# A change to a kernel

A Trainium2 kernel in raw Bass. Each change is traced through the code before it is run; then its result is given, and at the end why.

## The inputs

The reference program's inputs, by name, type and shape:

~~~text
x: float32 [3125, 256]
src: int32 [50000]
dst: int32 [50000]
edge_attr_16: float32 [50000, 16]
edge_type_3: int32 [50000]
node_type_6: int32 [3125]
L0_gnn_Wk: float32 [6, 256, 256]
L0_gnn_bk: float32 [6, 256]
L0_gnn_Wq: float32 [6, 256, 256]
L0_gnn_bq: float32 [6, 256]
L0_gnn_Wv: float32 [6, 256, 256]
L0_gnn_bv: float32 [6, 256]
L0_gnn_relation_pri: float32 [3, 8]
L0_gnn_Wa: float32 [3, 32, 32]
L0_gnn_Wm: float32 [3, 32, 32]
L0_gnn_ln_g: float32 [256]
L0_gnn_ln_b: float32 [256]
L0_mix_Wqkv: float32 [768, 256]
L0_mix_ln1_g: float32 [256]
L0_mix_ln1_b: float32 [256]
L0_mix_W1: float32 [256, 256]
L0_mix_b1: float32 [256]
L0_mix_W2: float32 [256, 256]
L0_mix_b2: float32 [256]
L0_mix_ln2_g: float32 [256]
L0_mix_ln2_b: float32 [256]
L0_ffn_attention_mask: float32 [8, 1, 1, 128]
L0_ffn_wr: float32 [256, 1]
L0_ffn_br: float32 [1]
L0_ffn_w1: float32 [256, 1024]
L0_ffn_b1: float32 [1024]
L0_ffn_w2: float32 [1024, 256]
L0_ffn_b2: float32 [256]
~~~

## The kernel

This version passes the check below. Parts that the changes do not touch are left out, as marked.

~~~python
from contextlib import ExitStack
import numpy as np
import concourse.bass as bass
import concourse.mybir as mybir
F32 = mybir.dt.float32
I32 = mybir.dt.int32
BF16 = mybir.dt.bfloat16
ALU = mybir.AluOpType
ACT = mybir.ActivationFunctionType
AX = mybir.AxisListType.X
ds = bass.ds
P = 128
N, D = 3125, 256
C = D // P
H, DK = 8, 32
NTY, ETY = 6, 3
TH = ETY * H
NT = -(-N // P)
NP = NT * P
LAST = N - (NT - 1) * P
# ... lines 21 to 25 left out
ET = NB * BT
NG = ET // EG
NHG = 2 * NG
# ... lines 29 to 32 left out
WN = 21
KW = WN * ETY
NPASS = -(-N // (2 * WN))
ERAW = -(-ET // P)
UN, CG = 6, 3
# ... lines 38 to 41 left out
SELECT_STEPS = 1 + C + 1 + 4
NU = -(-NG // UN)
# ... lines 44 to 53 stand in the diff
KSEL = max(1, int(0.5 * N)) - 1
EPS_LN, EPS_ATTN = 1e-5, 1e-6
BIG = -3.0e38
EMPTY = -1.0e30
BITS, ROUNDS = 4, 8
GT, NQ, COUNT_AT = 2, 2, 28
# ... lines 60 to 62 left out
def build(nc, a, out):
# ... lines 64 to 67 left out
    xn_d = scratch("xn_scratch", (NP, D))
    mix_d = scratch("mix_scratch", (NP, D))
    agg_d = scratch("agg_scratch", (AR, D))
# ... lines 71 to 74 left out
    with ExitStack() as ctx:
# ... lines 76 to 82 left out
            def take(self, *shape):
                n = int(np.prod(shape))
                v = self.t[:, self.at:self.at + n]
                self.at += n
                assert self.at <= self.size, self.at
                if len(shape) == 2:
                    return v.rearrange("p (a b) -> p a b", b=shape[1])
                if len(shape) == 3:
                    return v.rearrange("p (a b c) -> p a b c", b=shape[1], c=shape[2])
                if len(shape) == 4:
                    return v.rearrange("p (a b c d) -> p a b c d", b=shape[1], c=shape[2], d=shape[3])
                return v
        ident = sb("ident", [P, P])
        identb = sb("identb", [P, P], BF16)
        ones = sb("ones", [P, P])
# ... lines 98 to 101 left out
        vecs = {n: sb("v_" + n, [P, D]) for n in vec_names}
# ... lines 103 to 122 left out
        bad = sb("bad", [P, 2])
# ... lines 124 to 127 left out
        tail_i = sb("tail_i", [P, 2], I32)
        node_i3 = sb("node_i3", [P, NT], I32)
        step_f = sb("step_f", [P, NHG])
        big = Arena("big", NG * C * 2 * KW + RING_BIG * EG * 2 * D)
# ... lines 132 to 145 left out
        base0 = big.take(NHG)
# ... lines 147 to 267 left out
        node_f, last_f, cnt_f, is_head, no_row = (edge.take(NT) for _ in range(5))
        last_i, cnt_i = (edge.take(NT).bitcast(I32) for _ in range(2))
        junk = edge.take(NHG)
# ... lines 271 to 273 left out
        fw2 = big.take(FJ, D)
        stg = [big.take(C, ETY, UN * RW) for _ in range(2)]
        keep = big.take(2, UN // CG, D)
# ... lines 277 to 284 stand in the diff
        cols_c = big.take(C, NP)
        ga, xn = big.take(GR, D), big.take(GR, D)
# ... lines 287 to 295 stand in the diff
        flip_i, top_i, digit_i, theta_i = (big.take(1).bitcast(I32) for _ in range(4))
        reach = big.take(15, NT)
# ... lines 298 to 302 left out
        psum = ctx.enter_context(nc.psum_tensor("ps", [P, 8 * 512], F32))
        ps = [psum[:, i * 512:(i + 1) * 512] for i in range(8)]
        hslot = [psum[:, i * 1024:(i + 1) * 1024] for i in range(2)]
        stage_sems, stage_no, settled = [], [0], [None]
        def sem(name):
            stage_sems.append(nc.alloc_semaphore(name=f"s{stage_no[0]}_{name}"))
            return stage_sems[-1]
# ... lines 310 to 338 left out
        class Chain:
# ... lines 340 to 347 left out
            def due(self):
                self.eng.wait_ge(self.s, self.base + self.n)
# ... lines 350 to 353 left out
        def at_least(eng, event, count):
            if count > 0:
                eng.wait_ge(event, count)
# ... lines 357 to 388 left out
        xn_done, T_ps, cols_done, k_ps, min_done, exp_done, kf_done, acc_done = (
            sem(n) for n in ("xn", "xT_ps", "cols", "k_ps", "kmin", "kexp", "kf", "acc"))
# ... lines 391 to 405 left out
        with nc.Block() as block:
            @block.sync
            def _(sp):
# ... lines 409 to 420 left out
                sp.dma_start(rows[0:LAST, NT - 1, :], x_d[(NT - 1) * P:N, :]).then_inc(s_x, 16)
                full, per = (ERAW - 1) * P * P, ERAW - 1
                rest = (E - full) // P
                tail = E - full - rest * P
                for j, name in enumerate(("src", "dst", "edge_type_3")):
# ... lines 426 to 430 left out
                    sp.dma_start(raw[rest:rest + 1, j, per, 0:tail],
                                 flat_d[full + rest * P:E].rearrange("(r c) -> r c", r=1)).then_inc(s_edges, 16)
# ... lines 433 to 462 left out
                for t in range(ETY):
                    sp.dma_start(q_d[N:NP, t * D:(t + 1) * D], rows[LAST:P, NT - 1, :]).then_inc(s_padst, 16)
# ... lines 465 to 492 left out
            def _(pool):
# ... lines 494 to 502 left out
                c(pool.affine_select(out=ident[:, :], in_=ident[:, :], compare_op=ALU.not_equal, fill=1.0, base=0,
                                     pattern=[[-1, P]], channel_multiplier=1))
                c(pool.memset(tri, 1.0))
                c(pool.affine_select(out=tri, in_=tri, compare_op=ALU.is_ge, fill=0.0, base=-1,
                                     pattern=[[1, P]], channel_multiplier=-1))
# ... lines 508 to 515 left out
                c(pool.affine_select(out=valid[:, :], in_=valid[:, :], compare_op=ALU.is_ge, fill=0.0, base=E - 1,
                                     pattern=[[-P, ET]], channel_multiplier=-1))
                c(pool.memset(hmask, 1.0))
                for v, pat in ((hmask[:, 0:P].rearrange("p (g m) -> p g m", m=DK), [[-DK, 4], [0, DK]]),
                               (hmask[:, P:P + 4], [[-DK, 4]])):
                    c(pool.affine_select(out=v, in_=v, compare_op=ALU.is_ge, fill=0.0, base=0, pattern=pat,
                                         channel_multiplier=1))
                    c(pool.affine_select(out=v, in_=v, compare_op=ALU.is_ge, fill=0.0, base=DK - 1,
                                         pattern=[[-q[0], q[1]] for q in pat], channel_multiplier=-1))
# ... lines 525 to 527 left out
                def inverse_deviations(part):
                    first, end = PARTS[part], PARTS[part + 1]
                    pool.wait_ge(s_var, part + 1)
# ... lines 531 to 563 left out
                def store_kv(t):
# ... lines 565 to 567 left out
                    pool.indirect_dma_start(kv_d[:, :], where(t), tab_kv[:, t.k, :], None).then_inc(g_kvout[t.k], 16)
                def store_q(t):
# ... lines 570 to 572 left out
                    pool.indirect_dma_start(q_d[:, :], where(t), tab_q[:, t.k, :], None).then_inc(g_qout[t.k], 16)
# ... lines 574 to 581 left out
                def gained(t):
                    if t is None:
                        return
                    if t.t == 0:
                        pool.wait_ge(s_pri, 1)
                    seen(pool, m_xh, t)
                    seen(pool, m_c, t.at(-3))
                    pool.tensor_tensor(x1g[:, t.t % 3, :], xh[:, t.k, :], vecs["L0_mix_ln1_g"][:, :], ALU.mult).then_inc(m_xg, 1)
# ... lines 590 to 601 left out
            def _(act):
                def normalise(t):
# ... lines 604 to 607 left out
                    act.activation(rows[:, t, :], rows[:, t, :], ACT.Identity, bias=nmr_all[:, t:t + 1],
                                   scale=rstd_all[:, t:t + 1]).then_inc(xn_done, 1)
# ... lines 610 to 614 left out
                def front(t):
# ... lines 616 to 618 left out
                    act.activation(cols[:, :, t * P:(t + 1) * P], chunks(ps[t % 2][:, 0:D]), ACT.Copy).then_inc(cols_done, 1)
                front(0)
                for t in range(NT):
# ... lines 622 to 624 left out
                    act.activation(kmin[:, t % 2, :], ps[2 + t % 2][:, 0:D], ACT.Relu, scale=-1.0).then_inc(min_done, 1)
# ... lines 626 to 669 left out
                def centre(t):
# ... lines 671 to 675 left out
                    act.activation(xh[:, t.k, :], tx[:, t.k, :], ACT.Identity, bias=nmr[:, t.k:t.k + 1],
                                   scale=rss[:, t.k, 0:1]).then_inc(m_xh, 1)
                def elu(t):
# ... lines 679 to 682 left out
                    act.activation(qmin[:, t.k, :], ps[2][:, 0:D], ACT.Relu, scale=-1.0).then_inc(m_min, 1)
                    seen(act, m_kf, t.at(-2))
                    seen(act, m_min, t)
                    act.activation(qexp[:, t.k, :], qmin[:, t.k, :], ACT.Exp, scale=-1.0).then_inc(m_exp, 1)
# ... lines 687 to 714 left out
            def _(pe):
# ... lines 716 to 721 left out
                pe.matmul(ps[7][:, 256:256 + NTY * NT], ones[:, :], marked, start=True, stop=True).then_inc(s_tysum, 1)
# ... lines 723 to 748 left out
                for t in range(NT):
# ... lines 750 to 782 left out
                    if t == NT - 3:
                        pe.wait_ge(s_bad, 1)
                        pe.wait_ge(s_keys, 3)
                        pe.matmul(ps[7][:, 0:1], ones[:, :], bad[:, 0:1], start=True, stop=True).then_inc(s_badall, 1)
# ... lines 787 to 911 left out
            def _(dve):
# ... lines 913 to 923 left out
                v3 = "p (y t) -> p y t"
# ... lines 925 to 939 left out
                def front(part):
                    dve.wait_ge(s_rstd, part + 1)
                    for t in range(PARTS[part], PARTS[part + 1]):
                        dve.tensor_scalar(rows[:, t, :], rows[:, t, :], mv_all[:, t, 0:1], rstd_all[:, t:t + 1],
                                          ALU.subtract, ALU.mult).then_inc(xn_done, 1)
# ... lines 945 to 993 left out
                def distances():
                    c(dve.tensor_tensor(halves(rel), halves(dstf[:, :]),
                                        base0.rearrange("p (g k) -> p g k", k=1).to_broadcast([P, NHG, 2]), ALU.subtract))
                    c(dve.memset(next0, -BIG))
                    c(dve.tensor_tensor(next0[:, 0:NHG - 1], base0[:, 1:NHG], base0[:, 0:NHG - 1], ALU.subtract))
                def beyond():
                    c(dve.tensor_tensor(halves(past), halves(rel),
                                        next0.rearrange("p (g k) -> p g k", k=1).to_broadcast([P, NHG, 2]), ALU.is_gt))
                    c(dve.tensor_tensor(past, past, valid[:, :], ALU.mult))
                def outside():
# ... lines 1004 to 1009 stand in the diff
                    c(dve.tensor_scalar(pad_f, pad_f, float(NP + P), None, ALU.add))
# ... lines 1011 to 1013 left out
                    c(dve.scalar_tensor_tensor(slot_f, ps[4][:, 0:NS], float(P), slot_f, ALU.mult, ALU.add))
                    c(dve.tensor_tensor(slot_f, slot_f, empty_f, ALU.add))
                    c(dve.tensor_scalar(to_i, slot_f, float(-P), None, ALU.add))
# ... lines 1017 to 1021 left out
                    c(dve.tensor_tensor(vecs["L0_mix_ln2_b"][:, :], vecs["L0_mix_ln2_b"][:, :], vecs["L0_gnn_ln_b"][:, :],
                                        ALU.add))
# ... lines 1024 to 1166 left out
                    cm(dve.scalar_tensor_tensor(x2m[:, t.k, :], x2m[:, t.k, :], mvs[:, 2 + t.k, 0:1], vecs["L0_mix_ln2_g"][:, :],
                                                ALU.subtract, ALU.mult))
                    seen(dve, m_xin, t, 16)
                    cm(dve.tensor_tensor(xr[:, t.k, :], xr[:, t.k, :], vecs["L0_mix_ln2_b"][:, :], ALU.add))
# ... lines 1171 to 1188 left out
            ab, oh, oc, qd, pr, sc, ms, yd, ye, ud, ue = (sem(n) for n in (
# ... lines 1190 to 1259 left out
            def _(pool):
                def rows_of(g):
                    s = g % RING
                    at_least(pool, yd, g - RING + 1)
                    for k in range(EG):
# ... lines 1265 to 1271 stand in the diff
                rows_of(1)
                pool.wait_ge(s_end, 2)
                pool.iota(iota_mi, pattern=[[1, 64]], base=0, channel_multiplier=0).then_inc(s_ni, 1)
# ... lines 1275 to 1281 left out
                for ch in range(C):
                    v = selT[:, ch, :, :].rearrange("p t (g d) -> p t g d", d=DK)
                    c(pool.affine_select(out=v, in_=v, compare_op=ALU.not_equal, fill=1.0, base=-4 * ch,
                                         pattern=[[-H, ETY], [-1, 4], [0, DK]], channel_multiplier=1))
                c(pool.memset(sel96, 0.0))
                for q in range(4):
                    c(pool.affine_select(out=sel96, in_=sel96, compare_op=ALU.not_equal, fill=1.0, base=-TH * q,
                                         pattern=[[-1, TH]], channel_multiplier=1))
                assert c.n == SELECT_STEPS
                n = passes_of(pool)
                with pool.If(n > 1):
                    pool.wait_ge(fb_a, 1)
                    pool.iota(base_i[:, :], pattern=[[WN, NHG]], base=0, channel_multiplier=0)
                    pool.iota(fb_acc.bitcast(I32).rearrange("p a b -> p (a b)")[:, 0:KW + 1], pattern=[[1, KW + 1]], base=0,
                              channel_multiplier=0).then_inc(fb_v3, 1)
                    with pool.Fori(0, NB) as b:
# ... lines 1298 to 1304 left out
                        for k in range(BT):
                            pool.indirect_dma_start(kv[:, k // EG, k % EG, :], None, kv_d[0:N, :],
                                                    bass.IndirectOffsetOnAxis(ap=fb_idx[:, k:k + 1], axis=0)
                                                    ).then_inc(fb_b, 16)
# ... lines 1309 to 1315 stand in the diff
                def distances(g):
                    if not in_range(g):
# ... lines 1318 to 1320 left out
                    at_least(act, oh, g)
# ... lines 1322 to 1324 left out
                    act.activation(ohT[:, g % 2, :], dist, ACT.Relu, bias=ones[:, 0:1], scale=-1.0).then_inc(oh, 1)
                def onehots(g):
# ... lines 1327 to 1339 left out
                    act.activation(oneh[:, g % RING, :, :].rearrange("p k m -> p (k m)"), gap.rearrange("p a m -> p (a m)"),
                                   ACT.Relu, bias=ones[:, 0:1], scale=-1.0).then_inc(oc, 1)
# ... lines 1342 to 1348 left out
                def keep_rows(g):
# ... lines 1350 to 1355 left out
                    act.activation(rows_of_sums(g), sums_of(g), ACT.Copy).then_inc(ye, 1)
                def keep_sums(g):
# ... lines 1358 to 1360 left out
                    act.activation(ustore[:, g, :, :].rearrange("p c (g k) -> p c g k", g=2),
                                   sums_of(g).rearrange("p (c g k) -> p c g k", c=C, g=2)[:, :, :, 0:KW], ACT.Copy
                                   ).then_inc(ue, 1)
# ... lines 1364 to 1386 left out
                def spread_factors(k, ch):
                    act.wait_ge(mB, NB + C * (k - 1) + ch + 1)
                    act.activation(fsp[:, ch, :, :].rearrange("p t (b u) -> p (t b) u", u=2),
                                   fac_ps[ch].rearrange("p (a u) -> p a u", u=1).to_broadcast([P, ETY * NB, 2]),
                                   ACT.Copy).then_inc(s_zk, 1)
# ... lines 1392 to 1395 left out
                act.activation(zsb[0:4 * TH, :], z_ps, ACT.Copy).then_inc(s_zk, 1)
# ... lines 1397 to 1420 left out
            def _(pe):
# ... lines 1422 to 1471 left out
                def spread_maxima(b):
# ... lines 1473 to 1475 left out
                    at_least(pe, sbt, b)
                    pe.matmul(mB_ps, mall[0:TH, b:b + 1].to_broadcast([TH, P]), ident[0:TH, 0:TH],
                              start=True, stop=True).then_inc(mB, 1)
                def turn_bases(k):
                    pe.wait_ge(s_ed, 1 + k)
# ... lines 1481 to 1487 stand in the diff
                for b in range(-1, NB - 1):
                    if b == SEARCH_AT - 2:
# ... lines 1490 to 1531 left out
                with pe.If(n > 1):
# ... lines 1533 to 1538 left out
                    pe.matmul(ps[1][0:TH, 160:161], fb_m, ones[:, 0:1], start=True, stop=True).then_inc(fb_o, 1)
# ... lines 1540 to 1554 left out
            def _(dve):
# ... lines 1556 to 1595 left out
                def subtract(b):
# ... lines 1597 to 1653 left out
                def node_rows(chain, part):
                    if part == 0:
# ... lines 1656 to 1658 left out
                        chain(dve.tensor_copy(cnt_f, cnt_i))
                        chain(dve.tensor_copy(last_f, last_i))
                    elif part == 1:
                        chain(dve.tensor_tensor(last_f, node_f, last_f, ALU.subtract))
                        chain(dve.tensor_scalar(is_head, last_f, 0.0, None, ALU.is_equal))
                        chain(dve.tensor_scalar(no_row, cnt_f, 0.0, None, ALU.is_equal))
# ... lines 1665 to 1678 stand in the diff
                    elif step == 2:
                        tail_rows(chain)
# ... lines 1681 to 1734 left out
                with dve.If(n > 1):
                    dve.wait_ge(s_zk, 1 + C)
                    dve.wait_ge(ue, NG)
# ... lines 1738 to 1762 left out
                    dve.tensor_tensor(fb_s3, fb_s3, mB_ps.rearrange("p (e j) -> p e j", e=1).to_broadcast([P, ET, TH]),
                                      ALU.subtract).then_inc(fb_f1, 1)
# ... lines 1765 to 1821 left out
            s_zrow, s_zst = sem("zero_row"), sem("zero_row_stored")
            sc_first, sc_second, ck_ps, ck_kept = (sem(n) for n in (
                "scaled_first", "scaled_second", "rows_ps", "rows_kept"))
# ... lines 1825 to 1830 stand in the diff
                "xf", "row", "gate"))
            x3_T, x3_Tc, h_ps, hd, y_in, y_ok, out_ok, out_st = (sem(n) for n in (
                "xf_turned", "xf_copied", "h_ps", "h", "y_ps", "y", "out", "out_stored"))
            s_const3, s_cnt, s_tot, s_eq, s_eqsum, vsel = (sem(n) for n in (
                "select_constants", "counted", "counts_summed", "equals_marked", "equals_summed", "select_step"))
# ... lines 1836 to 1840 left out
            def chunks_through(k):
                return min(NCK, (k + 1) * (UN // CG))
            def scale(eng, k, ch):
                n, g0 = unit_groups(k), k * UN
                return eng.tensor_tensor(stg[k % 2][:, ch, :, 0:n * RW].rearrange("p t (g m) -> p t g m", g=n),
                                         ustore[:, g0:g0 + n, ch, :].rearrange("p g (m t) -> p t g m", t=ETY),
                                         fsp[:, ch, :, g0:g0 + n].rearrange("p t (g m) -> p t g m", m=1)
                                         .to_broadcast([P, ETY, n, RW]), ALU.mult)
# ... lines 1849 to 1868 left out
            def _(sp):
                sp.wait_ge(s_fresh, 1)
                sp.wait_ge(s_zrow, 1)
                sp.wait_ge(ue, NG)
                def load_part(i):
                    if i < len(MIX_PARTS):
                        t, n = MIX_PARTS[i]
                        sp.dma_start(rows[:, t:t + n, :], mix_d[t * P:(t + n) * P, :].rearrange("(t p) d -> p t d", p=P)
                                     ).then_inc(mix_in, 16)
                    elif i < len(MIX_PARTS) + C:
                        ch = i - len(MIX_PARTS)
                        sp.dma_start(fw1[:, ch, :], a["L0_ffn_w1"][ch * P:(ch + 1) * P, :]).then_inc(s_fw, 16)
                    elif i < len(MIX_PARTS) + C + 2:
                        j = (i - len(MIX_PARTS) - C) * FS
# ... lines 1883 to 1921 stand in the diff
                for t in range(NT):
                    n = P if t < NT - 1 else LAST
                    sp.wait_ge(out_ok, t + 1)
                    sp.dma_start(out[t * P:t * P + n, :], rows[0:n, t, :]).then_inc(out_st, 16)
                sp.wait_ge(out_st, 16 * NT)
            @block.gpsimd
# ... lines 1928 to 1960 stand in the diff
                    if not 0 <= t < NT:
                        return
                    pool.wait_ge(ready, t + 1)
# ... lines 1964 to 1984 stand in the diff
            def _(act):
                act.wait_ge(s_fresh, 1)
                for ck in range(NCK):
                    k, n = ck // (UN // CG), chunk_groups(ck) * RW
# ... lines 1989 to 1996 stand in the diff
                def puts(first, last):
                    for t in range(first, last):
                        put(t)
                    return max(first, last)
                def gelu(p, q):
                    w = nodes_in(p)
                    at_least(act, y_in, period(p - 1)[0] if p else 0)
# ... lines 2004 to 2010 left out
                for p in range(NPER + 1):
                    if p == 1:
                        n = puts(n, turned(y_slot(0)))
                    if p < NPER:
# ... lines 2015 to 2025 stand in the diff
                    if ck < 3:
                        pe.wait_ge(ue, NG - 2 + ck)
                    at_least(pe, ck_kept, ck - 3)
                    for ch, scaled in enumerate((sc_first, sc_second)):
                        pe.wait_ge(scaled, k + 1)
                        for t in range(ETY):
# ... lines 2032 to 2050 stand in the diff
                    ins.then_inc(x3_T, 1)
                def turns(first, last):
# ... lines 2053 to 2055 left out
                def up(p, q):
# ... lines 2057 to 2060 left out
                    for j in range(FS):
                        f = q * FS + j
                        for ch in range(C):
                            ins = pe.matmul(hslot[q % 2][:, j * GT * P:j * GT * P + w], fw1[:, ch, f * P:(f + 1) * P],
                                            cols[:, ch, at:at + w], start=(ch == 0), stop=(ch == C - 1))
                    ins.then_inc(h_ps, 1)
                def down(t):
# ... lines 2068 to 2073 stand in the diff
                                        start=(f == 0), stop=(f == FJ - 1))
                    ins.then_inc(y_in, 1)
                def count(slot):
                    r = slot - COUNT_AT
                    if 0 <= r < ROUNDS:
                        pe.wait_ge(x3_Tc, NT)
                        pe.wait_ge(s_cnt, r + 1)
                        pe.matmul(ps[7][:, 0:15], ones[:, :], counts, start=True, stop=True).then_inc(s_tot, 1)
                    elif r == ROUNDS:
                        pe.wait_ge(s_eq, 1)
                        pe.matmul(ps[7][:, 0:2 * NT], ones[:, :], marks.rearrange("p a t -> p (a t)"), start=True, stop=True)
# ... lines 2085 to 2092 stand in the diff
                        for q in range(NQ):
                            up(p, q)
# ... lines 2095 to 2102 left out
            def _(dve):
                c = Chain(dve, vc)
# ... lines 2105 to 2118 stand in the diff
                                      chunks(vecs["L0_ffn_b2"][:, :]), ALU.add).then_inc(y_ok, 1)
                def with_mix_input(i):
                    k = i % GR
                    dve.wait_ge(ga_in[k], 16 * (i // GR + 1))
                    dve.wait_ge(xn_in[k], 16 * (i // GR + 1))
                    dve.tensor_tensor(ga[:, k, :], ga[:, k, :], xn[:, k, :], ALU.add).then_inc(ad, 1)
                def gnn_stats(i):
                    dve.wait_ge(ad, i + 1)
                    dve.bn_stats(sm3[:, i % 3, :], ga[:, i % GR, :]).then_inc(st3, 1)
                def gnn_var(i):
                    dve.wait_ge(st3, i + 1)
                    at_least(dve, r3, 2 * (i - 2))
                    dve.bn_aggr(mv3[:, i % 3, :], sm3[:, i % 3, :]).then_inc(v3, 1)
                def gained(i):
                    dve.wait_ge(v3, i + 1)
                    at_least(dve, rwd, i - 2)
                    dve.scalar_tensor_tensor(gb[:, i % 3, :], ga[:, i % GR, :], mv3[:, i % 3, 0:1], vecs["L0_gnn_ln_g"][:, :],
                                             ALU.subtract, ALU.mult).then_inc(g1, 1)
                def with_rows(i):
                    dve.wait_ge(r3, 2 * i + 2)
# ... lines 2139 to 2144 left out
                def ffn_var(i):
                    dve.wait_ge(st4, i + 1)
                    at_least(dve, r4, 2 * (i - 2))
                    dve.bn_aggr(mv4[:, i % 3, :], sm4[:, i % 3, :]).then_inc(v4, 1)
                def normed(i):
                    dve.wait_ge(r4, 2 * i + 2)
                    dve.wait_ge(v4, i + 1)
                    at_least(dve, x3_T, i - XR + 1)
                    at_least(dve, gt, i - XR + 1)
                    dve.tensor_scalar(x3[:, i % XR, :], gb[:, i % 3, :], mv4[:, i % 3, 0:1], rs4[:, i % 3, 0:1], ALU.subtract,
                                      ALU.mult).then_inc(x3d, 1)
# ... lines 2156 to 2158 left out
                def gate(i):
                    at_least(dve, gt, i)
                    dve.tensor_tensor_reduce(xo2, x3[:, i % XR, :], wr[:, :], 1.0, 0.0, ALU.mult, ALU.add,
                                             w_all[:, i:i + 1]).then_inc(gt, 1)
                def stats_of(i):
                    with_mix_input(i)
# ... lines 2165 to 2178 stand in the diff
                    ffn_stats(1)
                    with_rows(2)
# ... lines 2181 to 2187 left out
                def normalise_pair(a):
# ... lines 2189 to 2200 left out
                    ffn_var(b)
                    row_so_far(a - 1)
# ... lines 2203 to 2208 stand in the diff
                for i in range(3, NT, 2):
                    normalise_pair(i)
# ... lines 2211 to 2217 left out
                dve.wait_ge(s_const3, 1)
# ... lines 2219 to 2313 left out
~~~

## The check

Each version is built for the chip and then run in the instruction-level simulator with its race detector on. The run must end, and the outputs must be finite and agree with the reference within bounds. A version can fail by a data race, a semaphore race, a deadlock, NaN or inf, wrong values, a read of memory that it has not written, or a refusal by the build. The simulator fills memory that was never written with NaN and refuses most reads of bytes that still belong to an earlier tile.

## Change 1, to the kernel above

~~~diff
--- before.py
+++ after.py
@@ -44,10 +44,17 @@
 NCK = -(-NG // CG)
 RW = 2 * WN
 CR = CG * RW
-HW = NHG // 2
-HALF_AT = 8
-T_AT = 1 + NG * RW
-AR = T_AT + NHG
+HALF_AT = 5
+H_OF = (2 * (HALF_AT + 1) * UN, NHG - 2 * (HALF_AT + 1) * UN)
+H_AT = (0, H_OF[0])
+HW = max(H_OF)
+EARLY = 5
+EARLY_AT = HALF_AT + 3
+STATS_AT = 13
+T_AT = 1
+W_AT = T_AT + NHG
+W_HALF = W_AT + H_OF[0] * WN
+AR = W_AT + NHG * WN
 GR, XR = 8, 6
 F = 4 * D
 FJ = F // P
@@ -277,8 +284,8 @@
         fsp = big.take(C, ETY, NG)
         FSP_FREE = max(g for g in range(NG) if g % RING == (big.at - 1 - kv_at) // (EG * 2 * D)) + 1
         zrow = big.take(D)
-        same_h = [vecs[name][0:NHG // 2, 0:NHG] for name in ("L0_mix_ln1_g", "L0_mix_ln1_b")]
-        same_t = [vecs[name][0:NHG // 2, 0:NHG] for name in ("L0_mix_ln2_g", "L0_mix_ln2_b")]
+        same_h = [vecs[name][0:HW, 0:NHG] for name in ("L0_mix_ln1_g", "L0_mix_ln1_b")]
+        same_t = [vecs[name][0:HW, 0:NHG] for name in ("L0_mix_ln2_g", "L0_mix_ln2_b")]
         base_f = vecs["L0_mix_b2"][:, 0:NHG + 1]
         heads, tails, total = wqT, w1T, w2T
         big.reset()
@@ -287,9 +294,9 @@
         gb = big.take(3, D)
         x3 = big.take(XR, D)
         xo2 = big.take(D)
-        fh = big.take(2, FJ, GT * P)
         sm3, mv3, rs3 = big.take(3, 6), big.take(3, 2), big.take(3, 2)
         sm4, mv4, rs4 = big.take(3, 6), big.take(3, 2), big.take(3, 2)
+        fh = big.take(2, FJ, GT * P)
         tri3 = big.take(P)
         limit, room = big.take(1), big.take(1)
         digits_i, cand_i, bits_i = (big.take(15).bitcast(I32) for _ in range(3))
@@ -1004,6 +1011,8 @@
                     c(dve.tensor_tensor(rel, valid[:, :], inw, ALU.subtract))
                     c(dve.tensor_tensor(rel, rel, past, ALU.max))
                     c(dve.tensor_reduce(bad[:, 0:1], rel, AX, ALU.max))
+                    c(dve.scalar_tensor_tensor(bad[:, 0:1], base0[:, H_OF[0]:H_OF[0] + 1], float(EARLY * P), bad[:, 0:1],
+                                               ALU.is_lt, ALU.max))
                     dve.sem_inc(s_bad, 1)
                 def slots():
                     c(dve.tensor_scalar(pad_f, slot_j, float(P), iota_p[:, 0:1], ALU.mult, ALU.add))
@@ -1265,7 +1274,7 @@
                         e = EG * g + k
                         pool.indirect_dma_start(kv_slots[s][:, k, :], None, kv_d[0:N, :],
                                                 bass.IndirectOffsetOnAxis(ap=src_i[:, e:e + 1], axis=0)).then_inc(got[s], 16)
-                pool.iota(tail_i[:, :], pattern=[[HW * WN, 2]], base=1, channel_multiplier=WN)
+                pool.iota(tail_i[:, :], pattern=[[H_AT[1] * WN, 2]], base=W_AT, channel_multiplier=WN)
                 pool.iota(node_i3[:, :], pattern=[[P, NT]], base=0, channel_multiplier=1)
                 pool.wait_ge(s_end, 1)
                 rows_of(0)
@@ -1309,7 +1318,7 @@
                             pool.indirect_dma_start(fb_q[:, k, :], None, q_rows[0:N * ETY, :],
                                                     bass.IndirectOffsetOnAxis(ap=fb_idq[:, k:k + 1], axis=0)
                                                     ).then_inc(fb_b, 16)
-                    pool.iota(tail_i[:, :], pattern=[[HW * WN, 2]], base=1, channel_multiplier=WN)
+                    pool.iota(tail_i[:, :], pattern=[[H_AT[1] * WN, 2]], base=W_AT, channel_multiplier=WN)
                     pool.iota(node_i3[:, :], pattern=[[P, NT]], base=0, channel_multiplier=1).then_inc(fb_v3, 1)
             @block.scalar
             def _(act):
@@ -1481,7 +1490,7 @@
                     for part in range(2):
                         for o in range(2):
                             ins = pe.matmul(ps[0][0:HW, 2 * o + part:2 * o + part + 1],
-                                            base_f[0:1, part * HW + o:part * HW + o + HW], ones[0:1, 0:1], start=True, stop=True)
+                                            base_f[0:1, H_AT[part] + o:H_AT[part] + o + HW], ones[0:1, 0:1], start=True, stop=True)
                     ins.then_inc(s_baseT, 1)
                 pe.wait_ge(s_end, 2)
                 pe.wait_ge(s_ed, 1)
@@ -1665,14 +1674,14 @@
                         chain(dve.scalar_tensor_tensor(no_row, last_f, float(WN), no_row, ALU.is_ge, ALU.max))
                     elif part == 2:
                         chain(dve.scalar_tensor_tensor(last_f, cnt_f, float(WN), last_f, ALU.mult, ALU.add))
-                        chain(dve.scalar_tensor_tensor(cnt_f, cnt_f, float(T_AT + WN - 2), last_f, ALU.add, ALU.subtract))
+                        chain(dve.scalar_tensor_tensor(cnt_f, cnt_f, float(T_AT + WN - W_AT - 1), last_f, ALU.add, ALU.subtract))
                         chain(dve.tensor_tensor(cnt_f, cnt_f, is_head, ALU.mult))
                         chain(dve.tensor_tensor(last_f, last_f, cnt_f, ALU.add))
                     else:
-                        chain(dve.tensor_scalar(cnt_f, last_f, -1.0, float(WN - 1), ALU.mult, ALU.add))
+                        chain(dve.tensor_scalar(cnt_f, last_f, -1.0, float(WN - W_AT), ALU.mult, ALU.add))
                         chain(dve.tensor_tensor(cnt_f, cnt_f, no_row, ALU.mult))
                         chain(dve.tensor_tensor(last_f, last_f, cnt_f, ALU.add))
-                        chain(dve.tensor_scalar(node_i3[:, :], last_f, float(1 - WN), None, ALU.add))
+                        chain(dve.tensor_scalar(node_i3[:, :], last_f, float(W_AT - WN), None, ALU.add))
                 def search(chain, step, k):
                     if step in (0, 1):
                         shared_nodes(chain, step, k)
@@ -1825,6 +1834,7 @@
             ck_st, mix_in = pair("rows_stored"), sem("mix_in")
             s_fw, s_head, s_tails = sem("ffn_weights_in"), pair("heads_in"), pair("tails_in")
             s_total, s_totalk, s_totalst = pair("totals_ps"), pair("totals_kept"), sem("totals_stored")
+            s_earlyst = sem("early_totals_stored")
             ga_in, xn_in = ([sem(f"{n}{k}") for k in range(GR)] for n in ("agg_in", "xn_in"))
             ad, st3, v3, r3, g1, gs, st4, v4, r4, x3d, rwd, gt = (sem(n) for n in (
                 "with_xn", "gnn_stats", "gnn_var", "gnn_rstd", "gained", "summed", "ffn_stats", "ffn_var", "ffn_rstd",
@@ -1883,39 +1893,50 @@
                         sp.dma_start(fw2[:, j:j + FS, :], a["L0_ffn_w2"][j * P:(j + FS) * P, :].rearrange("(j p) d -> p j d", p=P)
                                      ).then_inc(s_fw, 16)
                 def load_heads(part):
-                    sp.dma_start(heads[0:HW, part, :],
-                                 agg_d[1 + part * HW * WN:1 + (part + 1) * HW * WN, :].rearrange("(p s) d -> p s d", s=WN)[:, 0, :]
+                    at = W_AT + H_AT[part] * WN
+                    sp.dma_start(heads[0:H_OF[part], part, :],
+                                 agg_d[at:at + H_OF[part] * WN, :].rearrange("(p s) d -> p s d", s=WN)[:, 0, :]
                                  ).then_inc(s_head[part], 16)
-                sp.dma_start(agg_d[0:1, :], zrow[0:1, :]).then_inc(s_zst, 16)
+                def store_totals(m, stored):
+                    sp.dma_start(agg_d[T_AT + H_AT[m]:T_AT + H_AT[m] + H_OF[m], :], total[0:H_OF[m], m, :]).then_inc(stored, 16)
+                def load_xn(t):
+                    at_least(sp, ad, t - GR + 1)
+                    sp.dma_start(xn[:, t % GR, :], xn_d[t * P:(t + 1) * P, :]).then_inc(xn_in[t % GR], 16)
+                sp.dma_start(agg_d[0:P, :], zrow).then_inc(s_zst, 16)
+                sp.dma_start(agg_d[P:W_AT, :], zrow[0:W_AT - P, :]).then_inc(s_zst, 16)
                 load_part(0)
+                load_part(1)
                 for k in range(NU):
                     sp.wait_ge(ck_kept, chunks_through(k))
                     ck0 = k * (UN // CG)
                     full = sum(1 for ck in range(ck0, chunks_through(k)) if chunk_groups(ck) == CG)
                     if full:
-                        sp.dma_start(agg_d[1 + ck0 * CR:1 + (ck0 + full) * CR, :].rearrange("(c p) d -> p c d", p=CR),
+                        sp.dma_start(agg_d[W_AT + ck0 * CR:W_AT + (ck0 + full) * CR, :].rearrange("(c p) d -> p c d", p=CR),
                                      keep[0:CR, k % 2, 0:full, :]).then_inc(ck_st[k % 2], 16)
                     else:
                         n = chunk_groups(ck0) * RW
-                        sp.dma_start(agg_d[1 + ck0 * CR:1 + ck0 * CR + n, :], keep[0:n, k % 2, 0, :]).then_inc(ck_st[k % 2], 16)
-                    load_part(k + 1)
-                    if k == HALF_AT + 2:
+                        sp.dma_start(agg_d[W_AT + ck0 * CR:W_AT + ck0 * CR + n, :], keep[0:n, k % 2, 0, :]).then_inc(ck_st[k % 2], 16)
+                    if k == HALF_AT + 1:
                         for i in range(2):
                             sp.wait_ge(ck_st[i], 16 * ((HALF_AT + 2 - i) // 2))
                         load_heads(0)
+                    load_part(k + 2)
+                    if k == EARLY_AT:
+                        sp.wait_ge(s_zst, 32)
+                        sp.wait_ge(s_totalk[0], 1)
+                        store_totals(0, s_earlyst)
+                        sp.wait_ge(sc_first, EARLY_AT)
+                        sp.wait_ge(sc_second, EARLY_AT)
+                        for t in range(GR):
+                            load_xn(t)
                 for i in range(2):
                     sp.wait_ge(ck_st[i], 16 * ((NU + 1 - i) // 2))
                 load_heads(1)
-                def load_xn(t):
-                    at_least(sp, ad, t - GR + 1)
-                    sp.dma_start(xn[:, t % GR, :], xn_d[t * P:(t + 1) * P, :]).then_inc(xn_in[t % GR], 16)
-                sp.wait_ge(sc_first, NU)
-                sp.wait_ge(sc_second, NU)
-                for t in range(GR):
-                    load_xn(t)
+                for t in range(EARLY):
+                    sp.wait_ge(ga_in[t], 16)
                 for m in range(2):
-                    sp.wait_ge(s_totalk[m], 1)
-                    sp.dma_start(agg_d[T_AT + m * HW:T_AT + (m + 1) * HW, :], total[0:HW, m, :]).then_inc(s_totalst, 16)
+                    sp.wait_ge(s_totalk[m], 2 - m)
+                    store_totals(m, s_totalst)
                 sp.wait_ge(s_totalst, 32)
                 for t in range(GR, NT):
                     load_xn(t)
@@ -1928,33 +1949,30 @@
             def _(pool):
                 c = Chain(pool, pc)
                 pool.wait_ge(s_fresh, 1)
-                pool.wait_ge(s_zst, 16)
+                pool.wait_ge(s_zst, 32)
                 for i in range(2):
                     pool.wait_ge(ck_st[i], 16 * ((HALF_AT + 2 - i) // 2))
                 def load_tails(part):
-                    pool.indirect_dma_start(tails[0:HW, part, :], None, agg_d[0:1 + (T_AT - 1 if part else (HALF_AT + 1) * UN * RW), :],
-                                            bass.IndirectOffsetOnAxis(ap=tail_i[0:HW, part:part + 1], axis=0)
+                    pool.indirect_dma_start(tails[0:H_OF[part], part, :], None, agg_d[0:AR if part else W_HALF, :],
+                                            bass.IndirectOffsetOnAxis(ap=tail_i[0:H_OF[part], part:part + 1], axis=0)
                                             ).then_inc(s_tails[part], 16)
-                load_tails(0)
-                pool.wait_ge(sc_first, NU)
-                pool.wait_ge(sc_second, NU)
-                pool.iota(digits_i, pattern=[[1, 15]], base=1, channel_multiplier=0)
-                pool.memset(flip_i, -1)
-                pool.memset(top_i, -2 ** 31)
-                c(pool.memset(limit, -BIG))
-                c(pool.memset(tri3, 1.0))
-                c(pool.affine_select(out=tri3, in_=tri3, compare_op=ALU.is_ge, fill=0.0, base=-1,
-                                     pattern=[[1, P]], channel_multiplier=-1))
-                pool.affine_select(out=limit, in_=limit, compare_op=ALU.is_ge, fill=BIG, base=LAST - 1,
-                                   pattern=[[0, 1]], channel_multiplier=-1).then_inc(s_const3, 1)
-                for i in range(2):
-                    pool.wait_ge(ck_st[i], 16 * ((NU + 1 - i) // 2))
-                load_tails(1)
+                def select_constants():
+                    pool.wait_ge(sc_first, NU)
+                    pool.wait_ge(sc_second, NU)
+                    pool.iota(digits_i, pattern=[[1, 15]], base=1, channel_multiplier=0)
+                    pool.memset(flip_i, -1)
+                    pool.memset(top_i, -2 ** 31)
+                    c(pool.memset(limit, -BIG))
+                    c(pool.memset(tri3, 1.0))
+                    c(pool.affine_select(out=tri3, in_=tri3, compare_op=ALU.is_ge, fill=0.0, base=-1,
+                                         pattern=[[1, P]], channel_multiplier=-1))
+                    pool.affine_select(out=limit, in_=limit, compare_op=ALU.is_ge, fill=BIG, base=LAST - 1,
+                                       pattern=[[0, 1]], channel_multiplier=-1).then_inc(s_const3, 1)
                 def gather(t):
                     if t >= NT:
                         return
                     at_least(pool, g1, t - GR + 1)
-                    pool.indirect_dma_start(ga[:, t % GR, :], None, agg_d[0:AR, :],
+                    pool.indirect_dma_start(ga[:, t % GR, :], None, agg_d[0:W_HALF if t < EARLY else AR, :],
                                             bass.IndirectOffsetOnAxis(ap=node_i3[:, t:t + 1], axis=0)
                                             ).then_inc(ga_in[t % GR], 16)
                 def root(t, ready, mv, rs, done):
@@ -1964,21 +1982,31 @@
                     pool.tensor_scalar(rs[:, t % 3, 1:2], mv[:, t % 3, 1:2], EPS_LN, None, ALU.add).then_inc(done, 1)
                     pool.wait_ge(done, 2 * t + 1)
                     pool.tensor_tensor(rs[:, t % 3, 0:1], rs[:, t % 3, 1:2], nhalf[:, 0:1], ALU.pow).then_inc(done, 1)
-                pool.wait_ge(s_totalst, 32)
-                for t in range(3):
+                load_tails(0)
+                pool.wait_ge(sc_first, EARLY_AT)
+                pool.wait_ge(sc_second, EARLY_AT)
+                pool.wait_ge(s_earlyst, 16)
+                for t in range(EARLY):
                     gather(t)
                 root(0, v3, mv3, rs3, r3)
+                root(0, v4, mv4, rs4, r4)
                 root(1, v3, mv3, rs3, r3)
-                root(0, v4, mv4, rs4, r4)
-                gather(3)
-                gather(4)
                 root(2, v3, mv3, rs3, r3)
-                for t in range(1, NT, 2):
-                    if t > 1:
-                        root(t, v3, mv3, rs3, r3)
-                        root(t + 1, v3, mv3, rs3, r3)
+                for i in range(2):
+                    pool.wait_ge(ck_st[i], 16 * ((NU + 1 - i) // 2))
+                load_tails(1)
+                root(1, v4, mv4, rs4, r4)
+                root(2, v4, mv4, rs4, r4)
+                select_constants()
+                for t in range(3, NT, 2):
+                    root(t, v3, mv3, rs3, r3)
+                    root(t + 1, v3, mv3, rs3, r3)
                     root(t, v4, mv4, rs4, r4)
                     root(t + 1, v4, mv4, rs4, r4)
+                    if t == 3:
+                        pool.wait_ge(s_totalst, 32)
+                        gather(5)
+                        gather(6)
                     gather(t + 4)
                     gather(t + 5)
             @block.scalar
@@ -1989,8 +2017,15 @@
                     act.wait_ge(ck_ps, ck + 1)
                     at_least(act, ck_st[k % 2], 16 * (k // 2))
                     act.activation(keep[0:n, k % 2, ck % (UN // CG), :], ps[4 + ck % 4][0:n, 0:D], ACT.Copy).then_inc(ck_kept, 1)
-                act.wait_ge(s_total[0], 1)
-                act.activation(total[0:HW, 0, :], ps[0][0:HW, 0:D], ACT.Copy).then_inc(s_totalk[0], 1)
+                    if ck == chunks_through(EARLY_AT) - 1:
+                        act.wait_ge(s_total[0], 1)
+                        act.activation(total[0:H_OF[0], 0, :], ps[0][0:H_OF[0], 0:D], ACT.Copy).then_inc(s_totalk[0], 1)
+                def keep_totals():
+                    act.wait_ge(s_earlyst, 16)
+                    act.wait_ge(s_total[0], 2)
+                    act.wait_ge(s_total[1], 1)
+                    for m in range(2):
+                        act.activation(total[0:H_OF[m], m, :], ps[5][0:H_OF[m], m * D:(m + 1) * D], ACT.Copy).then_inc(s_totalk[m], 1)
                 def put(t):
                     act.wait_ge(x3_T, t + 1)
                     act.activation(cols[:, :, t * P:(t + 1) * P], chunks(ps[6 + t % 2][:, 0:D]), ACT.Copy).then_inc(x3_Tc, 1)
@@ -2015,11 +2050,21 @@
                         for q in range(NQ):
                             gelu(p, q)
                             n = puts(n, turned(up_slot(p, q)))
+                    if p == 0:
+                        keep_totals()
                     if p > 1:
                         for t in period(p - 1):
                             n = puts(n, turned(y_slot(t)))
             @block.tensor
             def _(pe):
+                def total_of(to, m, parts):
+                    n, at = H_OF[m], H_AT[m]
+                    for part in range(parts):
+                        pe.matmul(to[0:n, :], same_h[part][0:H_OF[part], at:at + n], heads[0:H_OF[part], part, :],
+                                  start=(part == 0), stop=False)
+                        ins = pe.matmul(to[0:n, :], same_t[part][0:H_OF[part], at:at + n], tails[0:H_OF[part], part, :],
+                                        start=False, stop=(part == parts - 1))
+                    return ins
                 pe.wait_ge(s_fresh, 1)
                 for ck in range(NCK):
                     k, n, at = ck // (UN // CG), chunk_groups(ck) * RW, ck % (UN // CG) * CR
@@ -2032,19 +2077,19 @@
                             ins = pe.matmul(ps[4 + ck % 4][0:n, ch * P:(ch + 1) * P], stg[k % 2][:, ch, t, at:at + n],
                                             bd_m[:, t, :], start=(t == 0), stop=(t == ETY - 1))
                     ins.then_inc(ck_ps, 1)
-                for part in range(2):
-                    pe.wait_ge(s_head[part], 16)
+                    if ck == chunks_through(EARLY_AT) - 1:
+                        pe.wait_ge(s_head[0], 16)
+                        pe.wait_ge(s_tails[0], 16)
+                        total_of(ps[0][:, 0:D], 0, 1).then_inc(s_total[0], 1)
+                def all_totals():
+                    pe.wait_ge(s_head[1], 16)
+                    pe.wait_ge(s_tails[1], 16)
                     for m in range(2):
-                        pe.matmul(ps[m][0:HW, 0:D], same_h[part][:, m * HW:(m + 1) * HW], heads[0:HW, part, :],
-                                  start=(part == 0), stop=False)
-                    pe.wait_ge(s_tails[part], 16)
-                    for m in range(2):
-                        ins = pe.matmul(ps[m][0:HW, 0:D], same_t[part][:, m * HW:(m + 1) * HW], tails[0:HW, part, :],
-                                        start=False, stop=(part == 1))
-                        if part == 1:
-                            ins.then_inc(s_total[m], 1)
+                        total_of(ps[5][:, m * D:(m + 1) * D], m, 2).then_inc(s_total[m], 1)
                 def turn(t):
                     pe.wait_ge(x3d, t + 1)
+                    if t < 2:
+                        pe.wait_ge(ck_kept, NCK - 2 + 2 * t)
                     at_least(pe, x3_Tc, t - 1)
                     for ch in range(C):
                         ins = pe.transpose(ps[6 + t % 2][:, ch * P:(ch + 1) * P], x3[:, t % XR, ch * P:(ch + 1) * P], ident[:, :])
@@ -2068,6 +2113,9 @@
                     p, at = period_of(t), place(t) * P
                     pe.wait_ge(hd, (p + 1) * NQ)
                     at_least(pe, y_ok, t - 1)
+                    if t == 1:
+                        pe.wait_ge(s_totalk[0], 2)
+                        pe.wait_ge(s_totalk[1], 1)
                     m = P if t < NT - 1 else LAST
                     for f in range(FJ):
                         ins = pe.matmul(ps[4 + t % 2][0:m, 0:D], fh[:, p % 2, f, at:at + m], fw2[:, f, :],
@@ -2085,8 +2133,11 @@
                         pe.matmul(ps[7][:, 64:64 + NT], tri3, marks[:, 0, :], start=True, stop=True).then_inc(s_eqsum, 1)
                 pe.wait_ge(s_fw, 16 * (C + 2))
                 n = turns(0, 1)
+                pe.wait_ge(s_totalk[0], 1)
                 for p in range(NPER + 1):
                     if p == 1:
+                        all_totals()
+                        pe.wait_ge(ck_kept, NCK)
                         down(0)
                         n = turns(n, turned(y_slot(0)))
                     if p < NPER:
@@ -2105,14 +2156,6 @@
                 dve.wait_ge(s_fresh, 1)
                 dve.wait_ge(s_zk, 1 + C)
                 dve.memset(zrow, 0.0).then_inc(s_zrow, 1)
-                for k in range(NU):
-                    if k == 0 or (k + 1) * UN > NG - 4:
-                        dve.wait_ge(ue, min(NG, max(NG - 4, (k + 1) * UN)))
-                    at_least(dve, ck_ps, chunks_through(k - 2) if k > 1 else 0)
-                    scale(dve, k, 0).then_inc(sc_first, 1)
-                    scale(dve, k, 1).then_inc(sc_second, 1)
-                dve.wait_ge(s_total[1], 1)
-                dve.tensor_copy(total[0:HW, 1, :], ps[1][0:HW, 0:D]).then_inc(s_totalk[1], 1)
                 def keep_y(t):
                     dve.wait_ge(y_in, t + 1)
                     dve.tensor_tensor(cols[:, :, t * P:(t + 1) * P], chunks(ps[4 + t % 2][:, 0:D]),
@@ -2165,14 +2208,12 @@
                     gnn_stats(i)
                     gnn_var(i)
                 def first_three():
-                    stats_of(0)
-                    stats_of(1)
-                    gained(0)
                     with_rows(0)
                     ffn_stats(0)
                     ffn_var(0)
+                    stats_of(1)
+                    normed(0)
                     stats_of(2)
-                    normed(0)
                     gained(1)
                     gained(2)
                     with_rows(1)
@@ -2203,6 +2244,19 @@
                     gate(a - 1)
                     normed(a)
                     normed(b)
+                for k in range(NU):
+                    if k == 0 or (k + 1) * UN > NG - 4:
+                        dve.wait_ge(ue, min(NG, max(NG - 4, (k + 1) * UN)))
+                    at_least(dve, ck_ps, chunks_through(k - 2) if k > 1 else 0)
+                    scale(dve, k, 0).then_inc(sc_first, 1)
+                    scale(dve, k, 1).then_inc(sc_second, 1)
+                    if k == STATS_AT:
+                        with_mix_input(0)
+                    if k == STATS_AT + 1:
+                        gnn_stats(0)
+                        gnn_var(0)
+                    if k == STATS_AT + 2:
+                        gained(0)
                 dve.wait_ge(mix_in, 16 * len(MIX_PARTS))
                 first_three()
                 n = 0
~~~

### Trace

1. Hunks, in order.
- Constants: `HALF_AT` 8→5; new `H_OF`, `H_AT`, `EARLY=5`, `EARLY_AT=8`, `STATS_AT=13`; `agg_d` becomes zero row, totals at `T_AT=1`, window rows at `W_AT`.
- `same_h`/`same_t` sliced `[0:HW]`.
- `fh` taken after `sm3..rs4` in `big`.
- `outside()` folds `base0[H_OF[0]] < EARLY*P` into `bad`.
- Both `tail_i` iotas rebased to `W_AT`.
- `turn_bases` reads `base_f` at `H_AT[part]`.
- `node_rows` offsets rebased.
- New `s_earlyst`.
- SP: two zero stores, `load_heads(0)` at k=6, early totals and `load_xn` at k=8, final totals after `ga_in` waits.
- Pool: early gathers bounded by `W_HALF`, roots reordered, `load_tails(1)` later.
- ACT: early copy from `ps[0]`; `keep_totals` from `ps[5]`.
- PE: `total_of` into `ps[0]` and `ps[5]`; new waits in `turn`, `down` and the period loop.
- DVE: scale loop moved, tile 0 statistics inside it; `first_three` reordered.

2. Shapes. `H_OF[0] = 2*6*6 = 72`. `STATS_AT + 2 = 15` needs NU ≥ 16, and the two zero stores need `P < W_AT ≤ 2P`. The old `HW = NHG//2` with `HALF_AT = 8` (108 half-groups) fits NG near 100, NU 17, `H_OF[1]` near 128. The lines fixing NG are left out. The `base_f` read ends at `72 + 1 + HW`, which is `NHG + 1` when `HW = H_OF[1]`, inside the slice.

3. Index arithmetic, with d = node − base and c = count. Part 2 gives `last = c*WN + d`. For a head d = 0: `cnt = c + T_AT + WN - W_AT - 1 - c*WN`, the sum is `c + T_AT + WN - W_AT - 1`, and adding `W_AT - WN` gives `T_AT + c - 1`. A non-head gets `W_AT + (c-1)*WN + d`. A `no_row` node gets `WN - W_AT + W_AT - WN = 0`. All three match the new layout.

4. Early bound. `bad` is raised when `base0[72] < 640`, so on the normal path nodes 0..639 lie in the first 72 half-groups. 72 of about 200 covers roughly 1100 nodes for even edges. Does a tail of part 0 leave `W_HALF`? If tails are last slots of their own half-group, row ≤ `W_AT + 72*21 - 1`. The lines adjusting `tail_i` are left out. Store k=5 ends at `W_AT + 12*126 = W_AT + 1512 = W_HALF`, so the bound equals the stored rows.

5. DRAM order in `agg_d`. `16*((5+2-i)//2)` is 48 for both i: stores 0,2,4 and 1,3,5. `load_tails(0)` reads `agg_d[0:W_HALF]`, which now spans the totals rows. `store_totals(0, s_earlyst)` follows `s_totalk[0]≥1` ← `s_total[0]≥1` ← `pe.wait_ge(s_tails[0], 16)`, so the read is complete first. The zero stores are covered by `s_zst ≥ 32` on SP and Pool. The final stores follow `ga_in[0..4] ≥ 16` and `s_tails[1]` through PE and ACT. `keep_totals` waits `s_earlyst` before rewriting `total`.

6. Does a `ck_st` wait become ambiguous? The Trainium skill, DMA: Bandwidth & Descriptors, warns that two DMAs in flight on one semaphore can fill each other's count. SP now waits `ck_st[0] ≥ 48` at k=6, directly after issuing store 6 on `ck_st[0]`. Store 6 needed `ck_kept ≥ 14`, and ACT at ck=12 did `at_least(act, ck_st[0], 48)`. So 48 was reached by stores 0,2,4 before store 6 was issued. For `ck_st[1]`, store 7 follows SP's own wait at 48. Pool's waits at 48 are first met by those same stores.

7. Aliasing in `big`: `ga`, `xn`, `gb`, `sm3` are written while `ustore` may still be scaled. They lie after `cols_c = C*NP = 6400` floats: `ga` 6400–8448, `xn` to 10496, `gb` to 11264, `x3` to 12800, `xo2` to 13056, statistics to 13076. If `ustore` starts the arena, as the size `NG*C*2*KW` suggests, a group is 252 floats and a unit 1512. The waits `sc_first/sc_second ≥ 8` cover units 0–7, floats 0–12096, which contains `xn` and `ga`. `gb`, `sm3`, `mv3` (unit 8 at most) are written by DVE at k ≥ 14; `at_least(dve, ck_ps, chunks_through(k-2))` orders them after those scales through PE. `fh` follows `h_ps` ← `normed(0)`, after the loop. The first `reset` layout is left out.

8. `ps[0]` and `ps[1]` against `hslot[0]`. `up(0,0)` follows `pe.wait_ge(s_totalk[0], 1)`, so ACT's early copy is finished. The earlier `turn_bases` use belongs to the previous stage.

9. `turn` into banks 6,7. Parity of NCK decides which chunk last used them. With NG=100, NCK=34: ck 30→bank 6, 31→bank 7, and waits of 32 and 34 cover both. In general the last bank-6 chunk could be NCK−1 only when `NCK % 4 == 3`; NG is unprinted.

10. `all_totals` into `ps[5]`. Chunks with `ck % 4 == 1` use bank 5, and ACT reads it in the chunk loop. `pe.wait_ge(ck_kept, NCK)` comes after `all_totals()`. Is the write still ordered? At p=0, `up(0,q)` multiplies `cols`, which needs `x3_Tc` from `put`, and ACT issues `put` after all chunk copies; with `GT=2` a turn of tile 1 also waits `ck_kept ≥ NCK`. If `turn(1)` runs in period 0 this closes directly; the wait lines of `up` are left out.

11. Two groups in bank 5. m=0 finishes (four matmuls, `stop`) before m=1's `start`. The Trainium skill, PSUM — Partial Sum Buffer, says a first matmul clears bits, not data, so m=0's columns 0–255 keep their sums. `keep_totals` waits both `s_total[0] ≥ 2` and `s_total[1] ≥ 1` before reading. `down(1)` writes bank 5 only after `s_totalk` 2 and 1, and DVE's `keep_y(1)` follows `y_in`.

12. Cycles. Early path: ACT at ck=17 needs PE's total, which needs heads (k=6) and tails; SP at k=8 needs `s_totalk[0]`, `sc ≥ 8`; no dependence on k=13. DVE at k=13 gets `ga_in[0]`, `xn_in[0]`. Pool: `root(0,v4)` needs `with_rows(0)`, after the scale loop and `mix_in`; `root(2,v3)` needs `stats_of(2)`, after `normed(0)`, which needs only `r4 ≥ 2`. The last `ck_st` stores need no Pool step behind Pool's own wait for them. ACT runs `keep_totals` after p=0's gelus and puts, while PE reaches `all_totals` at p=1 needing `s_tails[1]`, issued before `root(1,v4)`. A put of tiles up to 4 needs `root(3..4)`, which precede `s_totalst ≥ 32`. A turn of tile 5 or later in period 0 would close a cycle; `turned` is left out. `load_xn(8..)` follows the final stores, as `ad` requires from t = 13 on.

13. Do `load_part` counts suffice? Indices now run 0..NU+1 against 0..NU, so nothing is dropped. Each load of `rows` but the first and each load of `fw1` is issued one unit earlier, after `ue ≥ NG` as before; whether `fw2` overlaps live `ustore` depends on the unprinted layout.

14. Values. Early totals omit part 1, valid for heads below node 640 by step 4. `same_h[0]` rows 72..HW are no longer read. `keep_totals` increments are on separate semaphores.

15. Weighing. No printed line leads to a certain fault. The riskiest new access is the `all_totals` write to `ps[5]`, issued before `pe.wait_ge(ck_kept, NCK)`; `pe.wait_ge(ck_kept, NCK - 2 + 2 * t)` at t=1 closes it when `turn(1)` precedes p=1. Next come the early arena writes, closed by the `EARLY_AT` waits. A data race is the likeliest failure, but the forecast is a pass.

Verdict before the run: it passes the check (chance of passing: 57 in 100).

### Result

The version passed the check. It also gave the right result on a Trainium2 chip.

## Why change 1 passed

A near version failed with a data race:

~~~text
PsumBankConflict: PSUM bank conflict (core 0): Activation READ(ps) and the earlier PE WRITE(ps) both use PSUM bank 5, partitions 0-31, and nothing orders them: the earlier instruction is PE instruction #2327 and engine Activation is only synchronized with PE instructions through #2323.
Prior Instruction I-18637 :  PE Matmult out=[dt.float32@ps_set+2816:[[4096, 124], [1, 256]]] in=[dt.float32@wmix_set+768:[[2048, 124], [1, 256]], dt.float32@v_L0_mix_ln2_b_set+72:[[256, 124], [1, 124]]] start_tensor_calc=False stop_tensor_calc=True tile_size=(128, 128) tile_position=(0, 0)  update:S[s2_totals_ps1]++1
[cut]
~~~

From that version to this one:

~~~diff
--- before.py
+++ after.py
@@ -1903,5 +1903,6 @@
                     at_least(sp, ad, t - GR + 1)
                     sp.dma_start(xn[:, t % GR, :], xn_d[t * P:(t + 1) * P, :]).then_inc(xn_in[t % GR], 16)
-                sp.dma_start(agg_d[0:1, :], zrow[0:1, :]).then_inc(s_zst, 16)
+                sp.dma_start(agg_d[0:P, :], zrow).then_inc(s_zst, 16)
+                sp.dma_start(agg_d[P:W_AT, :], zrow[0:W_AT - P, :]).then_inc(s_zst, 16)
                 load_part(0)
                 load_part(1)
@@ -1922,4 +1923,5 @@
                     load_part(k + 2)
                     if k == EARLY_AT:
+                        sp.wait_ge(s_zst, 32)
                         sp.wait_ge(s_totalk[0], 1)
                         store_totals(0, s_earlyst)
@@ -1948,5 +1950,5 @@
                 c = Chain(pool, pc)
                 pool.wait_ge(s_fresh, 1)
-                pool.wait_ge(s_zst, 16)
+                pool.wait_ge(s_zst, 32)
                 for i in range(2):
                     pool.wait_ge(ck_st[i], 16 * ((HALF_AT + 2 - i) // 2))
@@ -2021,6 +2023,7 @@
                 def keep_totals():
                     act.wait_ge(s_earlyst, 16)
+                    act.wait_ge(s_total[0], 2)
+                    act.wait_ge(s_total[1], 1)
                     for m in range(2):
-                        act.wait_ge(s_total[m], 2 - m)
                         act.activation(total[0:H_OF[m], m, :], ps[5][0:H_OF[m], m * D:(m + 1) * D], ACT.Copy).then_inc(s_totalk[m], 1)
                 def put(t):
~~~

The weak spot is `ps[5]`, which now holds both totals: `total_of(ps[5][:, m * D:(m + 1) * D], m, 2)` puts m=0 in columns 0–255 and m=1 in 256–511. The deciding rule is in the Trainium skill, PSUM — Partial Sum Buffer: two engines on one bank × quadrant collide even at disjoint columns, so the guard goes by bank.

`keep_totals` holds `act.wait_ge(s_total[0], 2)` and `act.wait_ge(s_total[1], 1)` ahead of its loop, so all eight matmuls finish before ACT's first read.

The near version waited inside the loop with `act.wait_ge(s_total[m], 2 - m)`, so the m=0 copy was ordered only after m=0's group. The message fits. The write at `ps_set+2816` is 5·512+256, m=1's columns. Its operand `v_L0_mix_ln2_b_set+72` is `same_t[1]` at `H_AT[1]`, and it updates `s2_totals_ps1`. ACT was synchronized through #2323 and the write is #2327, a gap of four, the matmuls of m=1. The message is cut before it prints the read, but the only ACT read placed after the wait for m=0's group and before the wait for m=1's is the m=0 copy. The zero stores and `s_zst` waits that also differ touch `agg_d`, not PSUM.

Before the change a per-m wait sufficed, because `ps[m]` gave each total its own bank. On a chip the near version would risk `PSUM_COLLISION` and wrong reads (not run).

The trace in hindsight. Step 11 decided it by quoting both `keep_totals` waits, though it cited only the accumulation bits, not the bank-collision rule; step 15 ranked another access as riskiest.

Step 7, "statistics to 13076", is false: 2·(18+6+6) = 60 floats give 13116, still inside unit 8 (ends 13608).

Step 9 guessed "NG=100, NCK=34". The message's 124 partitions give NHG 196, NG 98, NCK 33. Chunks 30 and 31 last use banks 6 and 7, and the waits 31 and 33 cover them. Its "Parity of NCK decides" is false: the bank is `4 + ck % 4`, so NCK modulo 4 decides, and the wait `NCK - 2` at t=0 would miss the last bank-6 chunk at remainder 0 as well as at remainder 3.

Steps 2, 4, 7, 10, 12 and 13 rested on left-out lines. The pass settles their doubts for this input: tail bound, arena overlap, `all_totals` before `ck_kept`, the `turned` cycle, `fw2`.

To carry over. When a change packs two matmul results into column ranges of one PSUM bank, check that the first read by another engine waits for the last matmul into that bank, or that the later matmuls wait for that read; a wait only for the earlier group, whose columns it reads, does not order the later group's matmuls.
